# A change to a kernel

A Trainium2 kernel in raw Bass. Each change is traced through the code before it is run; then its result is given, and at the end why.

## The inputs

From the reference program:

~~~python
kernel_name = 'mk_seq_preln_d1_jaxref_r8_92c32f'
~~~

The reference program's inputs, by name, type and shape:

~~~text
L0_attn_x: float32 [16, 256, 128]
L0_attn_norm_w: float32 [128]
L0_attn_op_w: float32 [128, 128]
L0_attn_op_b: float32 [128]
L0_attn_f_in_w: float32 [514, 64]
L0_attn_f_conv_w: float32 [384, 4]
L0_attn_f_conv_b: float32 [384]
L0_attn_f_dt_bias: float32 [2]
L0_attn_f_A_log: float32 [2]
L0_attn_f_D: float32 [2]
L0_attn_f_gnorm_w: float32 [128]
L0_attn_f_outp_w: float32 [64, 128]
L0_attn_b_in_w: float32 [514, 64]
L0_attn_b_conv_w: float32 [384, 4]
L0_attn_b_conv_b: float32 [384]
L0_attn_b_dt_bias: float32 [2]
L0_attn_b_A_log: float32 [2]
L0_attn_b_D: float32 [2]
L0_attn_b_gnorm_w: float32 [128]
L0_attn_b_outp_w: float32 [64, 128]
L0_ffn_gate_w: float32 [64, 128]
L0_ffn_gate_bias: float32 [64]
L0_ffn_Wg: float32 [64, 88, 128]
L0_ffn_Wu: float32 [64, 88, 128]
L0_ffn_Wd: float32 [64, 128, 88]
L0_ffn_Sg: float32 [176, 128]
L0_ffn_Su: float32 [176, 128]
L0_ffn_Sd: float32 [128, 176]
~~~

## The kernel

This version passes the check below. Parts that the changes do not touch are left out, as marked.

~~~python
from contextlib import ExitStack
import concourse.bass as bass
from concourse import mybir
F32 = mybir.dt.float32
F32R = mybir.dt.float32r
ALU = mybir.AluOpType
ACT = mybir.ActivationFunctionType
X = mybir.AxisListType.X
P = 128
B, L, C = 16, 256, 128
T = B * L
HALF = C // 2
JT = L // P
NT = T // P
NHD = 2
HD = 64
LB = L + P
KCONV = 4
E, I, TOPK, NG, TOPG, SCALE = 64, 88, 8, 8, 4, 2.5
EPG = E // NG
SI = 2 * I
RC = E * I // P
SC = -(-SI // P)
NC = RC + SC
TB = 512
NB = T // TB
BT = TB // P
WCOLS = 3 * NC * P
WSTEP = WCOLS // (2 * B)
LAG = 3
HS = 256
PIECES = 24
EPS = 1e-5
TAPS = (((3, 2), (1, 0)), ((2, 3), (0, 1)))
LOWEST = -3.0e38
NCOL = 2 * (3 * KCONV + 3) + 7 + 4
CW, CB = (0, 15), (12, 27)
NWS = (30, 31)
NWN = 32
DCOL = (33, 34)
GN = (35, 36)
WDT = 37
ROW_DTB, ROW_ALOG, ROW_OPB, ROW_GB, NROW = 0, 4, 8, 8 + C, 8 + C + E
K_SCAN, K_TRI, NK = 0, LB, LB + NG * NG
def bidirectional_mamba_moe(nc, x_d, cols_d, rows_d, inw_d, mo_d, gwt_d, wall_d, const_d, out_d):
    decay_d = nc.dram_tensor("decay_scratch", (2 * NHD, T), F32, kind="Internal").ap()
    x2_d = nc.dram_tensor("x2_scratch", (T, C), F32, kind="Internal").ap()
    with ExitStack() as ctx:
        def sb(name, shape, dt=F32):
            return ctx.enter_context(nc.sbuf_tensor(name, shape, dt))
        def sem(name):
            return ctx.enter_context(nc.semaphore(name))
# ... lines 53 to 71 left out
        ARENA = 11850
        arena = sb("arena", [P, ARENA])
        used = [0]
        def cut(*shape):
# ... lines 76 to 82 left out
            if len(shape) == 2:
                return v.rearrange("p (a b) -> p a b", a=shape[0])
            if len(shape) == 3:
                return v.rearrange("p (a b c) -> p a b c", a=shape[0], b=shape[1])
            return v
        cols = cut(NCOL)
        mo_w = cut(2, P)
# ... lines 90 to 130 left out
        def x_block(n):
            if n in (4, 5):
                return w_stage[:, n - 4, 0:BT * C].rearrange("p (j c) -> p j c", j=BT)
            at = (n % 6) * BT
            return x_ring[:, at:at + BT, :]
        used[0] = mamba_end
        x2t = cut(BT, C)
# ... lines 138 to 186 left out
        bank = [ctx.enter_context(nc.psum_tensor(f"bank{i}", [P, 512], F32)) for i in range(8)]
# ... lines 188 to 243 left out
        x2_half = sem("x2_half")
        x2_ready = sem("x2_ready")
        x2_out = [sem(f"x2_out{i}") for i in range(2)]
        w_in = [sem(f"w_in{i}") for i in range(2)]
# ... lines 248 to 250 left out
        x2_in = sem("x2_in")
        stat2_ready = sem("stat2_ready")
        mv2_ready = sem("mv2_ready")
        rs2_half = sem("rs2_half")
# ... lines 255 to 259 left out
        x2T_copied = sem("x2T_copied")
        x3lo_ready = sem("x3lo_ready")
        logits_ready = sem("logits_ready")
        nexp_ready = sem("nexp_ready")
        route_link = sem("route_link")
        rwp_ready = sem("rwp_ready")
        rwT_ready = sem("rwT_ready")
        rwb_ready = sem("rwb_ready")
        up_ready = sem("up_ready")
        gate_ready = sem("gate_ready")
        s_ready = sem("s_ready")
        a_ready = sem("a_ready")
        hp_ready = sem("hp_ready")
        hv_ready = sem("hv_ready")
        hhi_ready = sem("hhi_ready")
        lop_ready = sem("lop_ready")
        lov_ready = sem("lov_ready")
        down_done = sem("down_done")
        ob_ready = sem("ob_ready")
        out_sent = sem("out_sent")
        block = ctx.enter_context(nc.Block())
        def sequences(eng, body):
            body(0, 0, 0)
            body(1, 0, 1)
            with eng.Fori(0, B // 2 - 2) as k:
                body(k * 2 + 2, k + 1, 0)
                body(k * 2 + 3, k + 1, 1)
            body(14, 7, 0)
            body(15, 7, 1)
        def blocks(eng, body):
            with eng.Fori(0, NB // 2 - 1) as k:
                body(k * 2, 0, True)
                body(k * 2 + 1, 1, True)
            body(NB - 2, 0, True)
            body(NB - 1, 1, False)
        def x3_bank(n):
            return 0 if isinstance(n, int) and n == 0 else 6
        def logit_bank(n):
            return 4 if isinstance(n, int) and n == 0 else 6
        def last(b, n):
            return isinstance(b, int) and b >= B - n
        def last_block(n, k):
            return isinstance(n, int) and n >= NB - k
        def barrier(eng, s):
            eng.sem_inc(s, 1)
            eng.wait_ge(s, 5)
        def bc(ap, axis, n):
            v = ap.unsqueeze(axis)
            shape = list(v.shape)
            shape[axis] = n
            return v.to_broadcast(shape)
        @block.sync
        def _(sp):
            sp.dma_start(cols, cols_d).then_inc(inw_in, 16)
            sp.dma_start(inw, inw_d).then_inc(inw_in, 16)
            x_v = x_d.rearrange("(n p) c -> p n c", p=P)
            for n in range(NB):
                if n >= 6:
                    sp.wait_ge(xproT_ready, n - 5)
                sp.dma_start(x_block(n), x_v[:, BT * n:BT * n + BT, :]).then_inc(x_all_in[n], 16)
                if n == 0:
                    sp.dma_start(scan_eye[:, :], const_d[:, K_SCAN:K_SCAN + LB]).then_inc(eye_in, 16)
                if n == 5:
                    sp.dma_start(rows[:, :], rows_d.partition_broadcast(P).rearrange("p a c -> p (a c)")).then_inc(params_in, 16)
                    sp.dma_start(mo_sb[0:HALF, :, :], mo_d).then_inc(params_in, 16)
                    sp.dma_start(gwt, gwt_d).then_inc(params_in, 16)
                    sp.dma_start(tri[:, :], const_d[:, K_TRI:NK]).then_inc(params_in, 16)
            x_seq = x_d.rearrange("(b j p) c -> p b j c", p=P, j=JT)
            x2_seq = x2_d.rearrange("(b j p) c -> p b j c", p=P, j=JT)
            def load_x(b, par):
                sp.dma_start(xt[par], x_seq[:, bass.ds(b, 1), :, :].rearrange("p o j c -> p (o j) c")).then_inc(x_in[par], 16)
            def load_decay(b, d):
                spans = (((1, 1, L - 1), (L + 1, P + 1, P - 1)), ((0, 0, P - 1), (P, 0, L - 1)))[d]
                for col, t, n in spans:
                    src = decay_d[NHD * d:NHD * d + NHD, bass.ds(b * L + t, n)].partition_broadcast(P)
                    sp.dma_start(decay[d][:, :, col:col + n], src).then_inc(decay_in[d], 16)
            x2_blk = x2_d.rearrange("(n j p) c -> p n j c", p=P, j=BT)
            def load_x2(n):
                sp.dma_start(x2t, x2_blk[:, bass.ds(n, 1), :, :].rearrange("p o j c -> p (o j) c")).then_inc(x2_in, 16)
            def load_w(b, j):
                sp.dma_start(w_stage[:, j, :], wall_d[:, bass.ds(b * (2 * WSTEP) + j * WSTEP, WSTEP)]).then_inc(w_in[j], 16)
# ... lines 341 to 352 left out
            def body(b, half, par):
                if isinstance(b, int) and b == B - 2:
                    sp.wait_ge(x2_out[0], 16)
                    sp.wait_ge(x2_out[1], 16)
                    load_x2(0)
                if not (isinstance(b, int) and b == 0):
                    for j in range(2):
                        sp.wait_ge(wlo_ready, b * 2 + j - 1)
                        load_w(b, j)
                if not last(b, 2):
                    sp.wait_ge(base_half, b * 2 + 2)
                    sp.wait_ge(u_ready, b * 2 + 2)
                    load_x(b + 2, par)
                if not last(b, 1):
                    for d in range(2):
                        sp.wait_ge(l_ready, b * 2 + d + 1)
                        load_decay(b + 1, d)
                if not (isinstance(b, int) and b == 0):
                    store_x2(b - 1, 1 - par)
            def store_x2(b, par):
                sp.wait_ge(x2_ready, b * 2 + 2)
                sp.dma_start(x2_seq[:, bass.ds(b, 1), :, :].rearrange("p o j c -> p (o j) c"), base[par]).then_inc(x2_out[par], 16)
            sequences(sp, body)
# ... lines 376 to 384 left out
            def out_body(n, par, more):
                if not last_block(n, 2):
                    sp.wait_ge(x2T_ready, n + 2)
                    sp.wait_ge(x3_ready, n * BT + 2 * BT)
                    load_x2(n + 2)
                sp.wait_ge(ob_ready, n + 3)
                sp.dma_start(out_blk[:, bass.ds(n, 1), :].rearrange("c o t -> c (o t)"), ob).then_inc(out_sent, 16)
# ... lines 392 to 394 left out
        def _(pool):
# ... lines 396 to 399 left out
            pool.memset(eps_t[:, :], EPS).then_inc(init_done, 1)
            for par in range(2):
                for part in (stack_hi, stack_lo):
                    pool.memset(part[par][0][:, 0:3].bitcast(mybir.dt.uint32), 0).then_inc(pads_ready, 1)
                    pool.memset(part[par][1][:, L - 1:L + 2].bitcast(mybir.dt.uint32), 0).then_inc(pads_ready, 1)
            pool.wait_ge(init_done, 5)
            for n in range(NB):
                pool.wait_ge(mv_ready, n * BT + BT)
                tokens = x_block(n)
                pool.tensor_tensor(tokens, tokens, bc(mv[:, n * BT:n * BT + BT, 0], 2, C), ALU.subtract).then_inc(centered, 1)
            pool.wait_ge(dt_ready, NB)
            for d, (c0, c1_) in enumerate(((0, L), (P - 1, LB - 1))):
                pool.memset(decay[d][:, :, c0:c0 + 1], 0.0).then_inc(pads_ready, 1)
                pool.memset(decay[d][:, :, c1_:c1_ + 1], 0.0).then_inc(pads_ready, 1)
            def y2(b, d):
                pool.wait_ge(y1_ready, b * 2 + d + 1)
                pool.wait_ge(silu_ready, b * 8 + 4 * d + 4)
                pool.tensor_tensor(yT[d], yT[d], szT[d], ALU.mult).then_inc(y2_ready, 1)
            def rms_factor(b):
                pool.wait_ge(msq_ready, b + 1)
                pool.tensor_tensor(rms, rms, half_neg[:, 0:2 * JT], ALU.pow).then_inc(rms_ready, 1)
            def rstd2(n):
                pool.wait_ge(mv2_ready, n * BT + BT)
                pool.tensor_tensor(rs2[:, 0, :], mv2[:, :, 1], eps_t[:, :], ALU.add).then_inc(rs2_half, 1)
                pool.wait_ge(rs2_half, n + 1)
                pool.tensor_tensor(rs2[:, 1, :], rs2[:, 0, :], half_neg[:, 0:BT], ALU.pow).then_inc(rs2_ready, 1)
            def low_part(b, j):
                pool.wait_ge(whi_ready, b * 2 + j + 1)
                at = bass.ds(b * (2 * WSTEP) + j * WSTEP, WSTEP)
                pool.tensor_tensor(w_lo[:, at], w_stage[:, j, :], w_hi[:, at].bitcast(F32), ALU.subtract).then_inc(wlo_ready, 1)
            def body(b, half, par):
                start = isinstance(b, int) and b == 0
                if not start:
                    y2(b - 1, 1)
                pool.wait_ge(base_half, b * 2 + 2)
                pool.tensor_tensor(base[par], base[par], bc(rows[:, ROW_OPB:ROW_OPB + C], 1, JT), ALU.add).then_inc(base_ready, 1)
                if isinstance(b, int) and b == B - 2:
                    rstd2(0)
                if not last(b, 2):
                    low_part(b, 0)
                if not start:
                    rms_factor(b - 1)
                if not last(b, 2):
                    low_part(b, 1)
                y2(b, 0)
            sequences(pool, body)
            y2(15, 1)
            low_part(14, 0)
            low_part(14, 1)
            rms_factor(15)
            low_part(15, 0)
            low_part(15, 1)
            pool.sem_inc(lop_ready, 2)
            pool.wait_ge(rms_ready, B)
            barrier(pool, mamba_over)
            def hidden(q, c):
                pool.wait_ge(a_ready, q + 1)
                pool.wait_ge(s_ready, q + 1)
                pool.wait_ge(lop_ready, q + 1)
                pool.tensor_tensor(h_t[c % 2][:, 0:HS], a_t[c % 2][:, 0:HS], s_t[c % 2][:, 0:HS], ALU.mult).then_inc(hp_ready, 1)
            hidden(0, 0)
            def blk(n, par, more):
                for c in range(NC):
                    q = n * NC + c
                    if more and c == 6:
                        rstd2(n + 1)
                    if more or c + 1 < NC:
                        hidden(q + 1, c + 1)
                    pool.wait_ge(hhi_ready, q + 1)
                    pool.tensor_tensor(h_lo[c % 2][:, 0:HS], h_t[c % 2][:, 0:HS], h_hi[c % 2][:, 0:HS].bitcast(F32), ALU.subtract).then_inc(lop_ready, 1)
            blocks(pool, blk)
        @block.scalar
        def _(act):
            act.wait_ge(inw_in, 32)
            act.wait_ge(init_done, 2)
            for g in range(3):
                for pair in range(2):
                    for s in range(2):
                        k = CW[1] + KCONV * g + TAPS[1][pair][s]
                        act.activation(wnat[:, 1, 2 * g + pair, HALF * s:HALF * s + HALF], inw[:, 1, 1 + g, :],
                                       ACT.Copy, scale=cols[:, k:k + 1])
# ... lines 481 to 508 left out
            def stacks(b, par):
                act.wait_ge(t_ready, b + 1)
                f, r = stack_hi[par]
                T0, T1 = bank[4][:, 0:L], bank[4][:, L:2 * L]
                act.activation(f[0:HALF, 2:2 + L], T0[0:HALF, :], ACT.Copy).then_inc(stack_ready, 1)
                act.activation(f[HALF:P, 3:3 + L], T0[HALF:P, :], ACT.Copy).then_inc(stack_ready, 1)
                act.activation(r[HALF:P, 0:L], T1[HALF:P, :], ACT.Copy).then_inc(stack_ready, 1)
                act.activation(r[0:HALF, 0:L - 1], T1[0:HALF, 1:L], ACT.Copy).then_inc(stack_ready, 1)
            def silus(b, d):
                start = isinstance(b, int) and b == 0
                if not start:
                    act.wait_ge(y1_ready, b * 2 + d - 1)
                    act.wait_ge(xtok_ready, b * 2 + d - 1)
                    act.wait_ge(g_ready, b * 2 + d - 1)
                    act.wait_ge(y2_ready, b * 2 + d - 1)
                act.wait_ge(proj_ready, b * 4 + 2 * d + 1)
                bias = cols[:, CB[d]:CB[d] + 3]
                p0, p1 = bank[2 * d], bank[2 * d + 1]
                act.activation(xT[d], p0[:, 0:L], ACT.Silu, bias=bias[:, 0:1]).then_inc(silu_ready, 1)
                act.activation(bT[d], p0[:, L:2 * L], ACT.Silu, bias=bias[:, 1:2]).then_inc(silu_ready, 1)
                act.wait_ge(proj_ready, b * 4 + 2 * d + 2)
                act.activation(cT[d], p1[:, 0:L], ACT.Silu, bias=bias[:, 2:3]).then_inc(silu_ready, 1)
                act.activation(szT[d], p1[:, L:2 * L], ACT.Silu).then_inc(silu_ready, 1)
            def squares(b, d):
                act.wait_ge(y2_ready, b * 2 + d + 1)
                if not (isinstance(b, int) and b == 0):
                    act.wait_ge(ssq_ready, b)
                act.activation(ysqT[d], yT[d], ACT.Square).then_inc(ysq_ready, 1)
            def residual(b, half, par):
                if isinstance(b, int) and b == 0:
                    act.wait_ge(norm_ready, 1)
                act.wait_ge(x_in[par], half * 16 + 16)
                if not (isinstance(b, int) and b < 2):
                    act.wait_ge(x2_out[par], half * 16)
                for j in range(JT):
                    act.activation(base[par][:, j, :], xt[par][:, j, :], ACT.Identity, bias=c2[:, bass.ds(b * JT + j, 1)],
                                   scale=c1[:, bass.ds(b * JT + j, 1)]).then_inc(base_half, 1)
            def x3_high(n, par):
                act.wait_ge(x3T_ready, n + 1)
                act.activation(x3_hi[par][:, :], bank[x3_bank(n)][:, :], ACT.Copy).then_inc(x3hi_ready, 1)
            def x2_copy(n, par):
                act.wait_ge(x2T_ready, n + 1)
                if not (isinstance(n, int) and n == 0):
                    act.wait_ge(ob_ready, n + 1)
                act.activation(x2T[par], bank[7][:, :], ACT.Copy).then_inc(x2T_copied, 1)
            def gate_exp(n):
                act.wait_ge(logits_ready, n + 1)
                act.activation(nexp, bank[logit_bank(n)][:, 0:BT * E].rearrange("p (a b) -> p a b", a=BT), ACT.Exp, scale=-1.0).then_inc(nexp_ready, 1)
            def high_part(b, j):
                act.wait_ge(w_in[j], b * 16 + 16)
                act.activation(w_hi[:, bass.ds(b * (2 * WSTEP) + j * WSTEP, WSTEP)], w_stage[:, j, :], ACT.Copy).then_inc(whi_ready, 1)
            stacks(0, 0)
            act.wait_ge(arg_ready, 1)
            act.activation(sp_arg, sp_abs, ACT.Exp, scale=-1.0).then_inc(dec_ready, 1)
            act.wait_ge(decT_ready, 1)
            act.activation(decT, bank[7][:, L:L + P], ACT.Copy).then_inc(decT_copied, 1)
            def body(b, half, par):
                start = isinstance(b, int) and b == 0
                silus(b, 0)
                if isinstance(b, int) and b == B - 1:
                    gate_exp(0)
                if not start:
                    squares(b - 1, 0)
                if not last(b, 1):
                    if not start:
                        act.wait_ge(proj_ready, b * 4)
                    stacks(b + 1, 1 - par)
                if not start:
                    squares(b - 1, 1)
                residual(b, half, par)
                if not last(b, 2):
                    high_part(b, 0)
                silus(b, 1)
                if isinstance(b, int) and b == B - 2:
                    x3_high(0, 0)
                if isinstance(b, int) and b == B - 1:
                    act.wait_ge(proj_ready, 4 * B)
                    high_part(B - 2, 0)
                    high_part(B - 2, 1)
                if not last(b, 2):
                    high_part(b, 1)
            sequences(act, body)
            squares(15, 0)
            squares(15, 1)
            high_part(15, 0)
            high_part(15, 1)
            def rw_copy(n, par):
                act.wait_ge(rwT_ready, n + 1)
                act.activation(rwb[par], bank[7][:, :], ACT.Copy).then_inc(rwb_ready, 1)
            def silu(q, c):
                act.wait_ge(gate_ready, q + 1)
                act.activation(s_t[c % 2], bank[c % 2][:, :], ACT.Silu).then_inc(s_ready, 1)
            x2_copy(0, 0)
            silu(0, 0)
            rw_copy(0, 0)
            act.wait_ge(rwb_ready, 1)
            barrier(act, mamba_over)
            def blk(n, par, more):
                for c in range(NC):
                    q = n * NC + c
                    if more:
                        if c == 12:
                            x3_high(n + 1, 1 - par)
                        if c == 13:
                            x2_copy(n + 1, 1 - par)
                        if c == 16:
                            gate_exp(n + 1)
                        if c == 42:
                            rw_copy(n + 1, 1 - par)
                    if more or c + 1 < NC:
                        silu(q + 1, c + 1)
                    act.wait_ge(hp_ready, q + 1)
                    act.wait_ge(hv_ready, q + 1)
# ... lines 622 to 625 left out
        def _(dve):
            links = [0]
            def link(ins):
                links[0] += 1
                ins.then_inc(link_v, 1)
                dve.wait_ge(link_v, links[0])
            factors = mean_rms.rearrange("p n k -> p (n k)")
            def normed(b, half, par):
                dve.wait_ge(x_in[par], half * 16 + 16)
                for j in range(JT):
                    src = bc(xt[par][:, j, :].rearrange("p (d c) -> p d c", d=2), 2, 2)
                    i = b * JT + j
                    dve.tensor_scalar(u2[:, j, :].rearrange("p (d r c) -> p d r c", d=2, r=2), src,
                                      factors[:, bass.ds(i * 2, 1)], factors[:, bass.ds(i * 2 + 1, 1)],
                                      ALU.subtract, ALU.mult).then_inc(u_ready, 1)
# ... lines 641 to 705 left out
            dve.tensor_tensor(gw_lo[:, :], gwt, gw_hi[:, :].bitcast(F32), ALU.subtract).then_inc(gw_ready, 1)
            def stack_low(b, par):
                dve.wait_ge(stack_ready, b * 4 + 4)
                fh, rh = (t[:, :].bitcast(F32) for t in stack_hi[par])
                f, r = stack_lo[par]
                T0, T1 = bank[4][:, 0:L], bank[4][:, L:2 * L]
                dve.tensor_tensor(f[0:HALF, 2:2 + L], T0[0:HALF, :], fh[0:HALF, 2:2 + L], ALU.subtract).then_inc(stacklo_ready, 1)
                dve.tensor_tensor(f[HALF:P, 3:3 + L], T0[HALF:P, :], fh[HALF:P, 3:3 + L], ALU.subtract).then_inc(stacklo_ready, 1)
                dve.tensor_tensor(r[HALF:P, 0:L], T1[HALF:P, :], rh[HALF:P, 0:L], ALU.subtract).then_inc(stacklo_ready, 1)
                dve.tensor_tensor(r[0:HALF, 0:L - 1], T1[0:HALF, 1:L], rh[0:HALF, 0:L - 1], ALU.subtract).then_inc(stacklo_ready, 1)
            def scan(b, d):
                if not (isinstance(b, int) and b == 0):
                    dve.wait_ge(y_ready, b * 2 + d - 1)
                else:
                    dve.wait_ge(pads_ready, 12)
                dve.wait_ge(decay_in[d], b * 32 + 32)
                way = slice(None, None, 1 if d == 0 else -1)
                for h in range(NHD):
                    ins = dve.tensor_tensor_scan(lmask[d][:, h, way], decay[d][:, h, way], scan_eye[:, way],
                                                 0.0, ALU.mult, ALU.add)
                ins.then_inc(l_ready, 1)
            def xdt_step(b, d):
                dve.wait_ge(xtok_ready, b * 2 + d + 1)
                if not (isinstance(b, int) and b == 0):
                    dve.wait_ge(y_ready, b * 2 + d - 1)
                dtv = dt_all.rearrange("p (b j) h -> p b j h", j=JT)[:, bass.ds(b, 1), :, NHD * d:NHD * d + NHD]
                dtv = dtv.rearrange("p o j h -> p (o j) h")
                dve.tensor_tensor(xdt[d], bank[5][:, 0:L].rearrange("p (j h c) -> p j h c", j=JT, h=NHD),
                                  bc(dtv, 3, HD), ALU.mult).then_inc(xdt_ready, 1)
            def m_step(b, d):
                dve.wait_ge(g_ready, b * 2 + d + 1)
                dve.wait_ge(l_ready, b * 2 + d + 1)
                dve.tensor_tensor(lmask[d], bc(bank[6][:, 0:LB], 1, NHD), lmask[d], ALU.mult).then_inc(m_ready, 1)
            def y1(b, d):
                dve.wait_ge(y_ready, b * 2 + d + 1)
                dve.wait_ge(silu_ready, b * 8 + 4 * d + 1)
                if not (isinstance(b, int) and b == 0):
                    dve.wait_ge(out_ready, b)
                    dve.wait_ge(ysq_ready, b * 2)
                dve.scalar_tensor_tensor(yT[d], xT[d], cols[:, DCOL[d]:DCOL[d] + 1], bank[7][:, 0:L],
                                         ALU.mult, ALU.add).then_inc(y1_ready, 1)
            def mean_square(b):
                dve.wait_ge(ssq_ready, b + 1)
                dve.wait_ge(x2_ready, b * 2)
                dve.tensor_scalar(rms, bank[7][:, L:L + 2 * JT], 1.0 / C, EPS, ALU.mult, ALU.add).then_inc(msq_ready, 1)
            def x2_step(b, par):
                dve.wait_ge(out_ready, b + 1)
                dve.wait_ge(rms_ready, b + 1)
                dve.wait_ge(base_ready, b + 1)
                for d in range(2):
                    for j in range(JT):
                        m = d * JT + j
                        dve.scalar_tensor_tensor(base[par][:, j, :], bank[4][:, m * P:m * P + P], rms[:, m:m + 1],
                                                 base[par][:, j, :], ALU.mult, ALU.add)\
                           .then_inc(x2_half if d == 0 else x2_ready, 1)
                    if d == 0:
                        dve.wait_ge(x2_half, b * 2 + 2)
            ROUTE = 34
            g8 = "p t (g e) -> p (t g) e"
            def route(n, piece):
                r = n * ROUTE
                def step(k, *ins):
                    if k > 1:
                        dve.wait_ge(route_link, r + k - 1)
                    op, *operands = ins
                    op(*operands).then_inc(route_link, 1)
                ch = choice.rearrange(g8, g=NG)
                tt, ts = dve.tensor_tensor, dve.tensor_scalar
                if piece == 0:
                    dve.wait_ge(nexp_ready, n + 1)
                    step(1, ts, choice, nexp, 1.0, None, ALU.add)
                elif piece <= BT:
# ... lines 778 to 797 left out
                elif piece in (11, 12):
                    gsv = gs.rearrange("p (t g) o -> p t (g o)", t=BT)
                    other, own = bc(gsv, 2, NG), bc(gsv, 3, NG)
                    if piece == 11:
                        step(18, tt, cmp1.rearrange("p t (g o) -> p t g o", g=NG), other, own, ALU.is_gt)
                    else:
                        step(19, tt, cmp2.rearrange("p t (g o) -> p t g o", g=NG), other, own, ALU.is_equal)
                elif piece == 13:
# ... lines 806 to 830 left out
                    step(30, ts, den, den, 1e-20, None, ALU.add)
                    step(31, dve.reciprocal, den, den)
                elif piece == 22:
                    step(32, ts, den, den, SCALE, None, ALU.mult)
                    step(33, tt, wsel, wsel, bc(den, 2, E), ALU.mult)
                elif piece == 23:
                    if not (isinstance(n, int) and n == 0):
                        dve.wait_ge(rwT_ready, n)
                    step(34, dve.tensor_copy, rwp[:, :, 0:E], wsel)
                    dve.tensor_copy(rwp[:, :, E:2 * E], wsel).then_inc(rwp_ready, 1)
            def stats2(n, t0, t1):
                if t0 == 0:
                    dve.wait_ge(x2_in, n * 16 + 16)
                for t in range(t0, t1):
                    dve.bn_stats(st2[:, t, :], x2t[:, t, :]).then_inc(stat2_ready, 1)
            def aggr2(n):
                for t in range(BT):
                    dve.bn_aggr(mv2[:, t, :], st2[:, t, :]).then_inc(mv2_ready, 1)
            def x3_step(n, t0, t1):
                if t0 == 0:
                    dve.wait_ge(rs2_ready, n + 1)
                for t in range(t0, t1):
                    dve.tensor_scalar(x3t[:, t, :], x2t[:, t, :], mv2[:, t, 0:1], rs2[:, 1, t:t + 1],
                                      ALU.subtract, ALU.mult).then_inc(x3_ready, 1)
            def x3_low(n, par):
                dve.wait_ge(x3hi_ready, n + 1)
                dve.tensor_tensor(x3_lo[par][:, :], bank[x3_bank(n)][:, :], x3_hi[par][:, :].bitcast(F32), ALU.subtract).then_inc(x3lo_ready, 1)
            stack_low(0, 0)
            normed(1, 0, 1)
            def body(b, half, par):
                start = isinstance(b, int) and b == 0
                final = isinstance(b, int) and b == B - 1
                before = isinstance(b, int) and b == B - 2
                if start:
                    stack_low(1, 1)
                scan(b, 0)
                if not start:
                    y1(b - 1, 1)
                if before:
                    stats2(0, 0, BT)
                scan(b, 1)
                if before:
                    dve.wait_ge(stat2_ready, BT)
                    aggr2(0)
                if not (start or final):
                    stack_low(b + 1, 1 - par)
                if before:
                    x3_step(0, 0, BT)
                xdt_step(b, 0)
                m_step(b, 0)
                if not start:
                    mean_square(b - 1)
                if final:
                    route(0, 0)
                    route(0, 1)
                xdt_step(b, 1)
                m_step(b, 1)
                if before:
                    x3_low(0, 0)
                if final:
                    for piece in range(2, 5):
                        route(0, piece)
                if not start:
                    x2_step(b - 1, 1 - par)
                if final:
                    for piece in range(5, 8):
                        route(0, piece)
                y1(b, 0)
                if not last(b, 2):
                    dve.wait_ge(t_ready, b + 2)
                    normed(b + 2, half + 1, par)
            sequences(dve, body)
            for piece in range(8, PIECES):
                if piece == 10:
                    y1(15, 1)
                if piece == 16:
                    mean_square(15)
                if piece == 21:
                    x2_step(15, 1)
                route(0, piece)
            dve.sem_inc(ob_ready, 2)
            dve.sem_inc(lov_ready, 2)
            dve.wait_ge(x2_ready, 2 * B)
            barrier(dve, mamba_over)
            def weigh(n, q, c, par):
                dve.wait_ge(up_ready, q + 1)
                if c % NC < RC:
                    if c % NC == 0:
                        dve.wait_ge(rwb_ready, n + 1)
                    dve.tensor_tensor(a_t[c % 2], bank[2 + c % 2][:, :], rwb[par], ALU.mult).then_inc(a_ready, 1)
                else:
                    dve.tensor_copy(a_t[c % 2], bank[2 + c % 2][:, :]).then_inc(a_ready, 1)
            def hidden(q, c):
                dve.wait_ge(a_ready, q + 1)
                dve.wait_ge(s_ready, q + 1)
                dve.wait_ge(lov_ready, q + 1)
                dve.tensor_tensor(h_t[c % 2][:, HS:TB], a_t[c % 2][:, HS:TB], s_t[c % 2][:, HS:TB], ALU.mult).then_inc(hv_ready, 1)
            weigh(0, 0, 0, 0)
            weigh(0, 1, 1, 0)
            hidden(0, 0)
            def step(n, c, par, more):
                q = n * NC + c
                if more:
                    if c in (3, 4):
                        stats2(n + 1, 2 * (c - 3), 2 * (c - 3) + 2)
                    if c == 5:
                        dve.wait_ge(stat2_ready, n * BT + 2 * BT)
                    if c in (8, 9):
                        x3_step(n + 1, 2 * (c - 8), 2 * (c - 8) + 2)
                    if c == 14:
                        x3_low(n + 1, 1 - par)
                    if 17 <= c < 17 + PIECES:
                        route(n + 1, c - 17)
                if more or c + 1 < NC:
                    hidden(q + 1, c + 1)
                if more and c == 5:
                    aggr2(n + 1)
                dve.wait_ge(hhi_ready, q + 1)
                dve.tensor_tensor(h_lo[c % 2][:, HS:TB], h_t[c % 2][:, HS:TB], h_hi[c % 2][:, HS:TB].bitcast(F32), ALU.subtract).then_inc(lov_ready, 1)
                if more or c + 2 < NC:
                    dve.wait_ge(hp_ready, q + 1)
                    if c + 2 < NC:
                        weigh(n, q + 2, c + 2, par)
                    else:
                        weigh(n + 1, q + 2, c + 2, 1 - par)
            for c in range(LAG):
                step(0, c, 0, True)
            def blk(n, par, more):
                for c in range(LAG, NC + LAG if more else NC):
                    step(n, c, par, more)
                dve.wait_ge(down_done, n * NC + NC + 2)
                dve.wait_ge(x2T_copied, n + 1)
                dve.wait_ge(out_sent, n * 16 + 16)
                dve.tensor_tensor(ob, bank[4 + par][:, :], x2T[par], ALU.add).then_inc(ob_ready, 1)
            blocks(dve, blk)
        @block.tensor
        def _(pe):
# ... lines 968 to 995 left out
            def decays_turned():
                pe.wait_ge(dec_ready, 1)
                pe.transpose(bank[7][:, L:L + P], sp_arg, ident).then_inc(decT_ready, 1)
            def tokensT(b):
                pe.wait_ge(u_ready, b * 2 + 2)
                for d in range(2):
                    for j in range(JT):
                        ins = pe.transpose(bank[4][:, d * L + j * P:d * L + j * P + P],
                                           u2[:, j, d * C:d * C + C], ident)
                ins.then_inc(t_ready, 1)
            def three(o, wk, hi, lo, first, final):
                pe.matmul(o, wk[0], hi, start=first, stop=False)
                pe.matmul(o, wk[1], hi, start=False, stop=False)
                return pe.matmul(o, wk[0], lo, start=False, stop=final)
            def proj(b, d, par):
                pe.wait_ge(stacklo_ready, b * 4 + 4)
                if not (isinstance(b, int) and b == 0):
                    pe.wait_ge(silu_ready, b * 8 + 4 * d - 4)
                elif d == 0:
                    pe.wait_ge(wplo_ready, 4)
                hi, lo = stack_hi[par][d], stack_lo[par][d]
                at_near, at_far = (2, 0) if d == 0 else (0, 2)
                for half in range(2):
                    for g in range(2):
                        w = 2 * half + g
                        o = bank[2 * d + half][:, g * L:g * L + L]
                        for k, at in ((2 * w, at_near), (2 * w + 1, at_far))[:2 if w < 3 else 1]:
                            ins = three(o, (wp_hi[:, d, k, :], wp_lo[:, d, k, :]), hi[:, at:at + L], lo[:, at:at + L],
                                        at == at_near, at == at_far or w == 3)
                    ins.then_inc(proj_ready, 1)
            def scores_of(b, d):
                pe.wait_ge(silu_ready, b * 8 + 4 * d + 3)
                if d or not (isinstance(b, int) and b == 0):
                    pe.wait_ge(m_ready, b * 2 + d)
                    pe.wait_ge(xdt_ready, b * 2 + d)
                G = bank[6]
                for j in range(JT):
                    ins = pe.transpose(bank[5][:, j * P:j * P + P], xT[d][:, j * P:j * P + P], ident)
                ins.then_inc(xtok_ready, 1)
                if d == 0:
                    pe.matmul(G[:, 0:L], bT[d][:, 0:P], cT[d][:, 0:L], start=True, stop=True)
                    ins = pe.matmul(G[:, L:LB], bT[d][:, P:L], cT[d][:, P:L], start=True, stop=True)
                else:
                    pe.matmul(G[:, 0:P], bT[d][:, 0:P], cT[d][:, 0:P], start=True, stop=True)
                    ins = pe.matmul(G[:, P:LB], bT[d][:, P:L], cT[d][:, 0:L], start=True, stop=True)
                ins.then_inc(g_ready, 1)
            def y_of(b, d):
                pe.wait_ge(m_ready, b * 2 + d + 1)
                pe.wait_ge(xdt_ready, b * 2 + d + 1)
                if d or not (isinstance(b, int) and b == 0):
                    pe.wait_ge(y1_ready, b * 2 + d)
                if not (isinstance(b, int) and b == 0):
                    pe.wait_ge(msq_ready, b)
                for h in range(NHD):
                    o = bank[7][HD * h:HD * h + HD, :]
                    m = lmask[d][:, h, :]
                    src, one, both = (0, 0, P) if d == 0 else (1, P, 0)
                    m0 = m[:, 0:L] if d == 0 else m[:, P:LB]
                    m1 = m[:, L:LB] if d == 0 else m[:, 0:P]
                    pe.matmul(o[:, one:one + P], xdt[d][:, src, h, :], m0[:, one:one + P], start=True, stop=True)
                    pe.matmul(o[:, both:both + P], xdt[d][:, src, h, :], m0[:, both:both + P], start=True, stop=False)
                    ins = pe.matmul(o[:, both:both + P], xdt[d][:, 1 - src, h, :], m1, start=False, stop=True)
                ins.then_inc(y_ready, 1)
            def out_of(b):
                pe.wait_ge(y2_ready, b * 2 + 2)
                pe.wait_ge(ysq_ready, b * 2 + 2)
                for d in range(2):
                    for j in range(JT):
                        m = d * JT + j
                        ins = pe.matmul(bank[7][:, L + m:L + m + 1], ysqT[d][:, j * P:j * P + P], ones[:, :], start=True, stop=True)
                ins.then_inc(ssq_ready, 1)
                if not (isinstance(b, int) and b == 0):
                    pe.wait_ge(x2_ready, b * 2)
                if isinstance(b, int) and b == B - 2:
                    pe.wait_ge(nexp_ready, 1)
                if not last(b, 2):
                    pe.wait_ge(stacklo_ready, b * 4 + 12)
                for d in range(2):
                    for j in range(JT):
                        m = d * JT + j
                        ins = pe.matmul(bank[4][:, m * P:m * P + P], yT[d][:, j * P:j * P + P], mo_w[:, d, :], start=True, stop=True)
                ins.then_inc(out_ready, 1)
            tokensT(0)
            decays_turned()
            def turn_x2(n):
                pe.wait_ge(x2_in, n * 16 + 16)
                if not (isinstance(n, int) and n == 0):
                    pe.wait_ge(rwb_ready, n)
                for t in range(BT):
                    ins = pe.transpose(bank[7][:, t * P:t * P + P], x2t[:, t, :], ident)
                ins.then_inc(x2T_ready, 1)
            def turn_x3(n):
                pe.wait_ge(x3_ready, n * BT + BT)
                if not (isinstance(n, int) and n == 0):
                    pe.wait_ge(nexp_ready, n)
                for t in range(BT):
                    ins = pe.transpose(bank[x3_bank(n)][:, t * P:t * P + P], x3t[:, t, :], ident)
                ins.then_inc(x3T_ready, 1)
            def logits(n, par):
                pe.wait_ge(x3lo_ready, n + 1)
                pe.wait_ge(gw_ready, 2)
                for t in range(BT):
                    o = bank[logit_bank(n)][:, t * E:t * E + E]
                    hi, lo = x3_hi[par][:, t * P:t * P + P], x3_lo[par][:, t * P:t * P + P]
                    pe.matmul(o, hi, gw_hi[:, :], start=True, stop=False)
                    pe.matmul(o, lo, gw_hi[:, :], start=False, stop=False)
                    ins = pe.matmul(o, hi, gw_lo[:, :], start=False, stop=True)
                ins.then_inc(logits_ready, 1)
            def body(b, half, par):
                start = isinstance(b, int) and b == 0
                if isinstance(b, int) and b == B - 1:
                    pe.wait_ge(x2_ready, 2 * (B - 2))
                    logits(0, 0)
                proj(b, 0, par)
                if not last(b, 1):
                    if not start:
                        pe.wait_ge(x2_ready, b * 2 - 2)
                    pe.wait_ge(stacklo_ready, b * 4 + 4)
                    tokensT(b + 1)
                if not start:
                    y_of(b - 1, 1)
                proj(b, 1, par)
                if isinstance(b, int) and b == B - 2:
                    pe.wait_ge(silu_ready, b * 8 + 4)
                    turn_x3(0)
                scores_of(b, 0)
                if not start:
                    out_of(b - 1)
                scores_of(b, 1)
                y_of(b, 0)
            sequences(pe, body)
            y_of(15, 1)
            out_of(15)
            pe.wait_ge(msq_ready, B)
            turn_x2(0)
            def w(kind, c):
                at = (kind * NC + c) * P
                return w_hi[:, at:at + P], w_lo[:, at:at + P]
            def turn_rw(n):
                pe.wait_ge(rwp_ready, n + 1)
                pe.wait_ge(x2T_copied, n + 1)
                for t in range(BT):
                    ins = pe.transpose(bank[7][:, t * P:t * P + P], rwp[:, t, :], ident)
                ins.then_inc(rwT_ready, 1)
            def gate_up(c, odd, par):
                hi, lo = x3_hi[par][:, :], x3_lo[par][:, :]
                three(bank[2 + odd][:, :], w(1, c), hi, lo, True, True).then_inc(up_ready, 1)
                three(bank[odd][:, :], w(0, c), hi, lo, True, True).then_inc(gate_ready, 1)
            pe.wait_ge(whi_ready, 2 * B)
            pe.wait_ge(wlo_ready, 2 * B)
            pe.wait_ge(silu_ready, 8 * B)
            gate_up(0, 0, 0)
            gate_up(1, 1, 0)
            turn_rw(0)
            pe.sem_inc(down_done, 2)
            pe.wait_ge(rwT_ready, 1)
            barrier(pe, mamba_over)
            pe.wait_ge(s_ready, 1)
            pe.wait_ge(a_ready, 1)
            gate_up(2, 0, 0)
            def blk(n, par, more):
                for c in range(NC):
                    q = n * NC + c
                    if more:
                        if c == 10:
                            turn_x2(n + 1)
                            turn_x3(n + 1)
                        if c == 14:
                            logits(n + 1, 1 - par)
                        if c == 40:
                            turn_rw(n + 1)
                    if more or c + LAG < NC:
                        pe.wait_ge(s_ready, q + 2)
                        pe.wait_ge(a_ready, q + 2)
                        gate_up((c + LAG) % NC, (c + LAG) % 2, par if c + LAG < NC else 1 - par)
                    if c == 0:
                        pe.wait_ge(ob_ready, n + 1)
                    pe.wait_ge(lop_ready, q + 3)
                    pe.wait_ge(lov_ready, q + 3)
                    three(bank[4 + par][:, :], w(2, c), h_hi[c % 2][:, :], h_lo[c % 2][:, :],
                          c == 0, c == NC - 1).then_inc(down_done, 1)
            blocks(pe, blk)
def kernel(**inputs):
    import numpy as np
    import concourse.bacc as bacc
    from concourse.bass_utils import run_bass_kernel_spmd as run
    a = {k: np.asarray(v) for k, v in inputs.items()}
    def at(name):
        return a["L0_attn_" + name]
    f32 = np.float32
    cols = np.zeros((P, NCOL), f32)
# ... lines 1187 to 1226 left out
    args = [nc.dram_tensor("in_" + k, v.shape, mybir.dt.from_np(v.dtype), kind="ExternalInput").ap() for k, v in arrays.items()]
    args.append(nc.dram_tensor("out_0", (C, T), F32, kind="ExternalOutput").ap())
    bidirectional_mamba_moe(nc, *args)
    r = run(nc, [{"in_" + k: v for k, v in arrays.items()}], core_ids=[0])
    return np.ascontiguousarray(r.results[0]["out_0"].T).reshape(B, L, C)
~~~

## The check

Each version is built for the chip and then run in the instruction-level simulator with its race detector on. The run must end, and the outputs must be finite and agree with the reference within bounds. A version can fail by a data race, a semaphore race, a deadlock, NaN or inf, wrong values, a read of memory that it has not written, or a refusal by the build. The simulator fills memory that was never written with NaN and refuses most reads of bytes that still belong to an earlier tile.

## Change 1, to the kernel above

~~~diff
--- before.py
+++ after.py
@@ -293,9 +293,9 @@
             body(NB - 2, 0, True)
             body(NB - 1, 1, False)
         def x3_bank(n):
+            return 4 if isinstance(n, int) and n == 0 else 6
+        def logit_bank(n):
             return 0 if isinstance(n, int) and n == 0 else 6
-        def logit_bank(n):
-            return 4 if isinstance(n, int) and n == 0 else 6
         def last(b, n):
             return isinstance(b, int) and b >= B - n
         def last_block(n, k):
@@ -433,14 +433,14 @@
                     y2(b - 1, 1)
                 pool.wait_ge(base_half, b * 2 + 2)
                 pool.tensor_tensor(base[par], base[par], bc(rows[:, ROW_OPB:ROW_OPB + C], 1, JT), ALU.add).then_inc(base_ready, 1)
-                if isinstance(b, int) and b == B - 2:
-                    rstd2(0)
                 if not last(b, 2):
                     low_part(b, 0)
                 if not start:
                     rms_factor(b - 1)
                 if not last(b, 2):
                     low_part(b, 1)
+                if isinstance(b, int) and b == B - 2:
+                    rstd2(0)
                 y2(b, 0)
             sequences(pool, body)
             y2(15, 1)
@@ -565,8 +565,6 @@
             def body(b, half, par):
                 start = isinstance(b, int) and b == 0
                 silus(b, 0)
-                if isinstance(b, int) and b == B - 1:
-                    gate_exp(0)
                 if not start:
                     squares(b - 1, 0)
                 if not last(b, 1):
@@ -576,12 +574,13 @@
                 if not start:
                     squares(b - 1, 1)
                 residual(b, half, par)
+                if isinstance(b, int) and b == B - 1:
+                    x3_high(0, 0)
                 if not last(b, 2):
                     high_part(b, 0)
                 silus(b, 1)
-                if isinstance(b, int) and b == B - 2:
-                    x3_high(0, 0)
                 if isinstance(b, int) and b == B - 1:
+                    gate_exp(0)
                     act.wait_ge(proj_ready, 4 * B)
                     high_part(B - 2, 0)
                     high_part(B - 2, 1)
@@ -864,48 +863,41 @@
                 if start:
                     stack_low(1, 1)
                 scan(b, 0)
+                if final:
+                    x3_step(0, 0, BT)
                 if not start:
                     y1(b - 1, 1)
-                if before:
-                    stats2(0, 0, BT)
                 scan(b, 1)
-                if before:
-                    dve.wait_ge(stat2_ready, BT)
-                    aggr2(0)
+                if final:
+                    x3_low(0, 0)
                 if not (start or final):
                     stack_low(b + 1, 1 - par)
-                if before:
-                    x3_step(0, 0, BT)
                 xdt_step(b, 0)
                 m_step(b, 0)
                 if not start:
                     mean_square(b - 1)
-                if final:
-                    route(0, 0)
-                    route(0, 1)
                 xdt_step(b, 1)
                 m_step(b, 1)
-                if before:
-                    x3_low(0, 0)
                 if final:
-                    for piece in range(2, 5):
-                        route(0, piece)
+                    y1(b, 0)
                 if not start:
                     x2_step(b - 1, 1 - par)
-                if final:
-                    for piece in range(5, 8):
-                        route(0, piece)
-                y1(b, 0)
+                if before:
+                    stats2(0, 0, BT)
+                    dve.wait_ge(stat2_ready, BT)
+                    aggr2(0)
+                if not final:
+                    y1(b, 0)
                 if not last(b, 2):
                     dve.wait_ge(t_ready, b + 2)
                     normed(b + 2, half + 1, par)
             sequences(dve, body)
-            for piece in range(8, PIECES):
-                if piece == 10:
+            for piece in range(PIECES):
+                if piece == 2:
                     y1(15, 1)
-                if piece == 16:
+                if piece == 9:
                     mean_square(15)
-                if piece == 21:
+                if piece == 15:
                     x2_step(15, 1)
                 route(0, piece)
             dve.sem_inc(ob_ready, 2)
@@ -1067,7 +1059,7 @@
                 if not (isinstance(b, int) and b == 0):
                     pe.wait_ge(x2_ready, b * 2)
                 if isinstance(b, int) and b == B - 2:
-                    pe.wait_ge(nexp_ready, 1)
+                    pe.wait_ge(x3lo_ready, 1)
                 if not last(b, 2):
                     pe.wait_ge(stacklo_ready, b * 4 + 12)
                 for d in range(2):
@@ -1103,9 +1095,6 @@
                 ins.then_inc(logits_ready, 1)
             def body(b, half, par):
                 start = isinstance(b, int) and b == 0
-                if isinstance(b, int) and b == B - 1:
-                    pe.wait_ge(x2_ready, 2 * (B - 2))
-                    logits(0, 0)
                 proj(b, 0, par)
                 if not last(b, 1):
                     if not start:
@@ -1114,10 +1103,13 @@
                     tokensT(b + 1)
                 if not start:
                     y_of(b - 1, 1)
+                if isinstance(b, int) and b == B - 1:
+                    pe.wait_ge(x2_ready, 2 * (B - 2))
+                    turn_x3(0)
                 proj(b, 1, par)
-                if isinstance(b, int) and b == B - 2:
+                if isinstance(b, int) and b == B - 1:
                     pe.wait_ge(silu_ready, b * 8 + 4)
-                    turn_x3(0)
+                    logits(0, 0)
                 scores_of(b, 0)
                 if not start:
                     out_of(b - 1)
@@ -1144,6 +1136,7 @@
             pe.wait_ge(whi_ready, 2 * B)
             pe.wait_ge(wlo_ready, 2 * B)
             pe.wait_ge(silu_ready, 8 * B)
+            pe.wait_ge(nexp_ready, 1)
             gate_up(0, 0, 0)
             gate_up(1, 1, 0)
             turn_rw(0)
~~~

### Trace

1. The diff in order.
 - `x3_bank(0)` becomes 4 and `logit_bank(0)` becomes 0. Other n keep bank 6.
 - Pool: `rstd2(0)` in body 14 moves behind `rms_factor(13)`, before `y2(14, 0)`.
 - ACT: `x3_high(0, 0)` moves to body 15 after `residual`. `gate_exp(0)` moves behind `silus(15, 1)`.
 - DVE body 14: `stats2`/`aggr2` go behind `x2_step(13)`.
 - DVE body 15: `x3_step` goes behind `scan(15, 0)`, `x3_low` behind `scan(15, 1)`, and `y1(15, 0)` before `x2_step(14)`. All route pieces run in the tail, with inserts at 2, 9 and 15.
 - PE `out_of(14)`: the `nexp_ready` wait becomes `x3lo_ready` 1.
 - PE body 15: `logits` leaves the start. `turn_x3(0)` sits after `y_of(14, 1)`, and `logits(0, 0)` after `proj(15, 1)`.
 - PE tail: a new `pe.wait_ge(nexp_ready, 1)` before `gate_up(0, 0, 0)`.

2. Bank 4 before `turn_x3(0)`. Its last users are `tokensT(15)`, read by `stacks(15)` and `stack_low(15)`, then `out_of(13)`, read by `x2_step(13)`. `proj(15, 0)` has waited for `stacklo_ready` 64, and `stack_low(15)` itself waited for `stack_ready` 64, so both readers are done. `pe.wait_ge(x2_ready, 2 * (B - 2))` is 28. `x2_step(13)` brings 26 to 28 with its d == 1 pair, after `x2_half` 28 covered its d == 0 pair. The bank is free.

3. Bank 4 after it. ACT reads it under `x3T_ready` 1, and DVE reads it under `x3hi_ready` 1, so the two readers do not overlap. Can `out_of(14)` overwrite it early? It now waits for `x3lo_ready` 1 under `b == B - 2`. The call is `out_of(b - 1)` with b = 15, an int, so the branch fires. The old `nexp_ready` wait protected logits in bank 4, which no longer live there.

4. Bank 0 for logits. `proj(15, 0)` writes banks 0 and 1, and `silus(15, 0)` reads them. `silu_ready` reaches 15*8+4 = 124 when all four activations finish, and PE waits for exactly 124 before `logits(0, 0)`. No later `proj` uses bank 0; `proj(15, 1)` uses 2 and 3. The next writer is `gate_up(0, 0, 0)` through `bank[odd]`, behind the added `nexp_ready` 1. Three matmuls per 64-column group open with `start=True` and finish before the next group opens, so no open partial sum loses its bits.

5. Pool order in body 14. `rstd2(0)` needs `mv2_ready` 4, which now comes after `x2_step(13)`. That step needs `rms_ready` 14, from `rms_factor(13)`, and `base_ready` 14. Both now precede `rstd2(0)` on Pool. `low_part` is skipped for b = 14. `y2(14, 0)` waits behind `rstd2(0)`, while `aggr2(0)` does not need `y2`. No cycle.

6. DVE body 14: `stats2` needs `x2_in` 16. SP loads it at the start of its body 14, behind `x2_out` 16 on both parities, long met. SP's preceding `store_x2(12)` needs `x2_ready` 26 from DVE body 13. `stat2_ready` 4 is waited before `aggr2`. Open.

7. Body 15, first half, as a possible ring. PE: `y_of(14, 1)` needs `m_ready` 30, `y1_ready` 29 and `msq_ready` 14, all from DVE body 14. `turn_x3(0)` then needs `x3_ready` 4. DVE: `scan(15, 0)` needs `y_ready` 29 from PE body 14, and `decay_in[0]` 512, which SP issues after `l_ready` 29 in body 14. `x3_step` needs `rs2_ready` 1, from Pool body 14. `y1(14, 1)` needs `y_ready` 30, and PE issued `y_of(14, 1)` before `turn_x3`. The ring does not close.

8. `x3_low` on DVE needs `x3_high` on ACT. Ahead of it on ACT: `silus(15, 0)` needs `proj_ready` 61 and `y2_ready` 29; `squares(14, 1)` needs `y2_ready` 30; `residual(15)` needs `x2_out[1]` 7*16 = 112. Value 30 comes from Pool's `y2(14, 1)` after `y1_ready` 30, and `y1(14, 1)` precedes `x3_low` on DVE. Value 112 is seven odd stores through b = 13, and SP body 14 issues that one after `x2_ready` 28. All are met without `x3_low`.

9. Body 15, second half. `logits` needs `x3lo_ready` 1, already signalled. `scores_of(15, 0)` gives `xtok_ready` 31 and `g_ready` 31 to DVE, giving `m_ready` 31. `out_of(14)` needs `y2_ready` 30 and `ysq_ready` 30, met, and gives `ssq_ready` 15 for `mean_square(14)`. `scores_of(15, 1)` needs `silu_ready` 127; ACT's `silus(15, 1)` needs `proj_ready` 63 and 64, issued before `logits`. `y_of(15, 0)` needs `msq_ready` 15, signalled before DVE's `xdt_step(15, 1)`. `y1(15, 0)` then gets `y_ready` 31.

10. Does `y1(15, 0)` before `x2_step(14)` overwrite live data? It writes `yT[0]`, whose readers are `y2(14, 0)`, `squares` and `out_of(14)`; `ysq_ready` 30 and `out_ready` 15 are both waited. It reads bank 7, and `y_of(15, 1)` waits for `y1_ready` 31. `x2_step(14)` reads bank 4, and `out_of(15)` waits for `x2_ready` 30. No write slips between.

11. Tail. `route(0, 0)` needs `nexp_ready` 1; ACT reaches `gate_exp(0)` after `silus(15, 1)`, independent of `y1(15, 1)`. Piece 2's `y1(15, 1)` needs `y_ready` 32, from PE's `y_of(15, 1)` once `m_ready` 32 and `y1_ready` 31 hold. Piece 9's `mean_square(15)` needs `ssq_ready` 16 and `x2_ready` 30; `out_of(15)` needs `y2_ready` 32 and `ysq_ready` 32, which follow. Piece 15's `x2_step(15)` needs `rms_ready` 16, and Pool gets there behind `low_part(14, *)`, fed by ACT's `high_part(14, *)` before `squares(15, 0)`. Every piece runs once, 0 to 23, so the `route_link` counts stay 1 to 34.

12. Same-engine data. The Trainium skill's VectorE page warns that a same-engine read after write needs a semaphore. `x3_step` reads `mv2` under `rs2_ready` 1, which stands behind `mv2_ready` 4, so `aggr2` is covered. `x3_low` reads no DVE result. The route steps chain through `route_link`.

13. Other n. `turn_x3`, `x3_low`, `logits` and `gate_exp` for n ≥ 1 still use bank 6. `turn_x2(0)` still follows `msq_ready` 16. Arena placement of `x3t`, `mv2` and the route tiles is partly left out. First uses move later. Lifetimes of `x3t`, `mv2` and `rs2` extend into body 15, beside `x2t`, which was already live that long.

14. Weighing: bank swap, waits and issue orders agree in every place traced. The riskiest new access is `out_of(14)` overwriting bank 4 after the x3 transposes, closed by `pe.wait_ge(x3lo_ready, 1)`. Next is `gate_up(0, 0, 0)` on bank 0, closed by the added `pe.wait_ge(nexp_ready, 1)`. The remaining doubt is the unseen arena overlap. The forecast is a pass.

Verdict before the run: it passes the check (chance of passing: 88 in 100).

### Result

The version passed the check.

## Why change 1 passed

A near version deadlocked:

~~~text
DeadlockException: Deadlock detected!
simulate(): machine quiescent with 7 timeline(s) still parked — deadlock:
  Core 0: DVE waits for PE, PE waits for DVE.
  The program has branches, so an instruction said to be still to come may never run.
  Core 0: DVE is stuck at I-4257 (EventSemaphore, just before kernel.py:732): xtok_ready (Sem150) is 30 and must be >= 31. PE I-7442 (Matmult, kernel.py:1025) would add 1, but comes 15 instructions after I-7425, where PE is stuck; 1 more instruction would add to it.
[cut]
~~~

From that version to this one:

~~~diff
--- before.py
+++ after.py
@@ -869,10 +869,10 @@
                     y1(b - 1, 1)
                 scan(b, 1)
+                if final:
+                    x3_low(0, 0)
                 if not (start or final):
                     stack_low(b + 1, 1 - par)
                 xdt_step(b, 0)
                 m_step(b, 0)
-                if final:
-                    x3_low(0, 0)
                 if not start:
                     mean_square(b - 1)
~~~

The weakest point is the order in body 15. PE issues `logits(0, 0)`, which starts with `pe.wait_ge(x3lo_ready, 1)`, before `scores_of(15, 0)`, the only source of `xtok_ready` 31 and `g_ready` 31. DVE must therefore complete `x3_low(0, 0)` before `xdt_step(b, 0)` and `m_step(b, 0)` block its in-order queue. The version does this with `if final: x3_low(0, 0)` directly after `scan(b, 1)`.

What stands before `x3_low` on DVE needs nothing that PE issues after `logits`: `y1(14, 1)` takes `y_ready` 30 from `y_of(14, 1)`, and `x3_high` takes its transposes from `turn_x3(0)`. Both come earlier on PE.

The near version had `x3_low(0, 0)` behind `m_step(b, 0)`. Its message shows DVE stuck with `xtok_ready` at 30, needing 31, while PE is stuck at I-7425, ahead of I-7442, which would add 1. The printed part of the message does not name PE's semaphore. It says that PE waits for DVE, and from `logits(0, 0)` up to the transposes of `scores_of(15, 0)` the only wait on DVE that its stuck queue has not yet met is `x3lo_ready` 1. That is a two-engine ring on every schedule. The deciding rule comes from the code: a wait on one engine's queue may not stand ahead of the instruction that meets it through another engine. The kernel before the change had `x3_low` in body 14 and `logits` at the start of body 15, so no such ring stood there.

On a chip. No chip run of this version is shown, and a pass in the simulator leaves that open.

The trace in hindsight. The forecast was right. Steps 7 to 9 decided it: they follow both queues through body 15 and find no ring. Step 9 has false words: `x3lo_ready` 1, "already signalled". Nothing orders `x3_low` ahead of PE's arrival; the wait in `logits` does, and it can be met because `x3_low` stands before `xdt_step(15, 0)`. Step 1 lists `x3_low` behind `scan(15, 1)`, but no step says that its place before `xdt_step(15, 0)` is what keeps the ring open, the point on which the near version failed. Step 13 left arena placement open, resting on left-out lines; the pass settles it for the simulator only.

To carry over. When work is moved within software-pipelined queues, check for each wait placed ahead of a producer on one engine that the instruction meeting it stands, on its own engine, before any wait for that producer.
